# A change to a kernel

A Trainium2 kernel in raw Bass. Each change is traced through the code before it is run; then its result is given, and at the end why.

## The inputs

The reference program's inputs, by name, type and shape:

~~~text
x: float32 [8, 512, 256]
ctx_1024: float32 [8, 512, 256]
mask_BxS2_bf1: bool [8, 512]
L0_attn_W_q: float32 [256, 256]
L0_attn_W_k: float32 [256, 256]
L0_attn_W_v: float32 [256, 256]
L0_attn_W_g: float32 [256, 256]
L0_attn_W_o: float32 [256, 256]
L0_attn_log_decay: float32 [256]
L0_xattn_Wq: float32 [256, 1024]
L0_xattn_bq: float32 [1024]
L0_xattn_Wk: float32 [256, 1024]
L0_xattn_bk: float32 [1024]
L0_xattn_Wv: float32 [256, 1024]
L0_xattn_bv: float32 [1024]
L0_xattn_Wo: float32 [1024, 256]
L0_xattn_bo: float32 [256]
L0_ffn_fast_b: float32 [16, 16]
L0_ffn_w_fc: float32 [1024, 256]
L0_ffn_w_proj: float32 [256, 1024]
L0_ffn_u: float32 [1024, 16]
L0_ffn_v: float32 [16, 256]
L0_ffn_gate: float32 []
~~~

## The kernel

This version passes the check below. Parts that the changes do not touch are left out, as marked.

~~~python
from contextlib import ExitStack
import concourse.bass as bass
from concourse import mybir
ACT = mybir.ActivationFunctionType
ALU = mybir.AluOpType
AX = mybir.AxisListType
F32 = mybir.dt.float32
F32R = mybir.dt.float32r
BF16 = mybir.dt.bfloat16
U8 = mybir.dt.uint8
P = 128
B, T, D = 8, 512, 256
DK = D // P
NT = T // P
CHUNK = 32
HEADS, DH = 16, 64
HD = HEADS * DH
PAIRS = HEADS // 2
HALF = PAIRS // 2
HID = 1024
HK = HID // P
# ... lines 22 to 24 left out
LOWEST = -3e38
SCALE = DH ** -0.5
def split_matmul(pe, out, terms):
    n = len(terms)
    for i, (lh, ll, rh, rl) in enumerate(terms):
        pe.matmul(out, lh, rh, start=(i == 0), stop=False)
        pe.matmul(out, lh, rl, start=False, stop=False)
        mm = pe.matmul(out, ll, rh, start=False, stop=(i == n - 1))
    return mm
def full_matmul(pe, out, terms):
    for i, (l, r) in enumerate(terms):
        mm = pe.matmul(out, l, r, start=(i == 0), stop=(i == len(terms) - 1))
    return mm
def f32(ap):
    return ap.bitcast(F32)
# ... lines 40 to 46 left out
def decoder_layer(nc, a, out):
    x1_dram = nc.dram_tensor("x1_scratch", [D, B * T], F32, kind="Internal").ap()
    y2_dram = nc.dram_tensor("y2_scratch", [D, B * T], F32, kind="Internal").ap()
    with ExitStack() as whole:
        def sb(ctx, name, shape, dt):
            return ctx.enter_context(nc.sbuf_tensor(name, shape, dt))
        def sem(name):
            return whole.enter_context(nc.semaphore(name))
# ... lines 55 to 66 left out
        ps = whole.enter_context(nc.psum_tensor("ps", [P, 8, T], F32))
# ... lines 68 to 70 left out
        with ExitStack() as attention:
# ... lines 72 to 75 left out
            c["wo"] = sb(attention, "wo", [P, PAIRS, D], F32)
            with ExitStack() as ctx:
                la = linear_attention_phase(block, ctx, sb, sem, a, c, ps, x1_dram)
            with ExitStack() as ctx:
                ca = cross_attention_phase(block, ctx, sb, sem, a, c, ps, x1_dram, y2_dram, la, f)
        ffn_phase(block, f, ca, c, sem, y2_dram, out)
class Tail:
    pass
class FeedForward:
    RH = 4
    def __init__(self, ctx, sb, named_sem, c, ps):
        def sem(name):
            return named_sem("c_" + name)
        def sems(*names):
            return [sem(n) for n in names]
        self.c = c
# ... lines 92 to 100 stand in the diff
        self.sq2_sum, self.sq3_sum = (sb(ctx, n, [P, T], F32) for n in ("sq2_sum", "sq3_sum"))
        self.x_hi, self.x_lo = (sb(ctx, "cx_" + n, [P, 2, DK, T], F32R) for n in ("hi", "lo"))
        self.dev3, self.x3 = (sb(ctx, n, [P, DK, T], F32) for n in ("dev3", "x3"))
        self.est3, self.inv3, self.rs3 = (sb(ctx, n + "3", [P, T], F32) for n in ("est", "inv", "rs"))
        sb(ctx, "attention_tail", [P, 18 * T], F32)
# ... lines 106 to 111 stand in the diff
            "sq2_out", "sq2_sum_out", "var2_ps", "est2_out", "rs2_out", "x2_out", "x_split")
        self.h_ps, self.relu_out, self.hi_out, self.rr_out, self.lo_out, self.p_ps, self.y3_out = sems(
            "h_ps", "relu_out", "hi_out", "rr_out", "lo_out", "p_ps", "y3_out")
        self.HIDDEN = [ps[:, i, :] for i in (5, 6, 1, 2)]
# ... lines 116 to 122 stand in the diff
        for k in range(DK):
            act.activation(self.w_hi[:, k], self.c["wfc"][:, k], ACT.Copy).then_inc(self.w_round, 1)
    def weights_lo(self, dve, k):
        dve.wait_ge(self.w_round, k + 1)
        dve.tensor_tensor(self.w_lo[:, k], self.c["wfc"][:, k], f32(self.w_hi[:, k]), ALU.subtract).then_inc(
            self.w_split, 1)
    def ternary(self, pool):
        pool.tensor_copy(self.tern[:], self.c["tern"][:]).then_inc(self.tern_out, 1)
    def norm2_square(self, act, b, par):
        if par:
            act.wait_ge(self.y_in[1], 8 * (b - 1) + 16)
        else:
            act.wait_ge(self.y_in[0], 8 * b + 16)
        if not (isinstance(b, int) and b == 0):
            act.wait_ge(self.sq2_sum_out, b)
        act.activation(self.sq2[:], self.y2[:, par], ACT.Square).then_inc(self.sq2_out, 1)
    def norm_root(self, act, stat, norm, var_ps, est_out, rs_out, b, first):
        est, inv = norm
        act.wait_ge(var_ps, b + 1)
        if not first:
            act.wait_ge(rs_out, 2 * b)
        act.activation(inv[:], stat, ACT.Ln, bias=self.c["eps"][:, 0:1]).then_inc(est_out, 1)
        act.wait_ge(est_out, 3 * b + 1)
# ... lines 146 to 151 stand in the diff
        dve.wait_ge(self.sq2_out, b + 1)
        if not first:
            dve.wait_ge(self.var2_ps, b)
        dve.tensor_tensor(self.sq2_sum[:], self.sq2[:, 0], self.sq2[:, 1], ALU.add).then_inc(self.sq2_sum_out, 1)
    def var2_first(self, pe):
        pe.wait_ge(self.sq2_sum_out, 1)
        pe.matmul(self.STAT2_FIRST, self.c["mean_w"][:], self.sq2_sum[:], start=True, stop=True).then_inc(
            self.var2_ps, 1)
    def inverse_root(self, dve, stat, norm, est_out, rs_out, b):
        est, inv, rs = norm
        dve.wait_ge(est_out, 3 * b + 3)
        dve.scalar_tensor_tensor(out=rs[:], in0=stat, scalar=self.c["eps"][:, 0:1], in1=inv[:], op0=ALU.add,
                                 op1=ALU.mult).then_inc(rs_out, 1)
        dve.wait_ge(rs_out, 2 * b + 1)
# ... lines 166 to 184 stand in the diff
    la = Tail()
    wfc = sb(ctx, "wfc_raw", [P, DK, HID], F32)
# ... lines 187 to 198 left out
    w_hi["WoT"] = sb(ctx, "WoT_l0_hi", [P, DK, D], F32R)
    w_lo["WoT"] = sb(ctx, "WoT_l0_lo", [P, DK, D], F32R)
# ... lines 201 to 206 left out
    v = sb(ctx, "v_tok", [P, NT, D], F32)
# ... lines 208 to 235 left out
    v_ps, v_out, s_ps, s_out = sem("v_ps"), sem("v_out"), sem("s_ps"), sem("s_out")
    o_ps, gate_used, og_split = sem("o_ps"), sem("gate_used"), sem("og_split")
    y_ps, y_out = sem("y_ps"), sem("y_out")
    y_sum_out, sq_sum_out = sem("y_sum_out"), sem("sq_sum_out")
    mean_ps, dev_out, sq_out, var_ps = sem("mean_ps"), sem("dev_out"), sem("sq_out"), sem("var_ps")
    est_out, rs_out, x1_out, stored = sem("est_out"), sem("rs_out"), sem("x1_out"), sem("stored")
# ... lines 242 to 246 left out
    QO, G, VY, S, ST = ps[:, 0:2, :], ps[:, 2:4, :], ps[:, 4:6, :], ps[:, 6, :], ps[:, 7, :]
# ... lines 248 to 288 left out
        la.store_last = store_last
    @block.gpsimd
    def _(pool):
# ... lines 292 to 312 left out
        for k in range(DK):
            rows = slice(k * HK // DK, (k + 1) * HK // DK)
# ... lines 315 to 318 left out
    def _(act):
# ... lines 320 to 337 left out
        def values(b):
            for n in range(2):
                act.wait_ge(v_ps, 2 * b + n + 1)
                act.activation(v[:, 2 * n:2 * n + 2], VY[:, n].rearrange("p (t n) -> p t n", n=D),
                               ACT.Copy).then_inc(v_out, 1)
            if not (isinstance(b, int) and b == 0):
                act.preload_act_table_set("natural_log_exp_and_others")
# ... lines 345 to 369 left out
        la.square_last = lambda: square(B - 1)
        la.deviation_last = lambda: deviation(B - 1)
    @block.vector
    def _(dve):
# ... lines 374 to 424 left out
        def sum_squares(b):
            dve.wait_ge(sq_out, b + 1)
            dve.wait_ge(mean_ps, b + 1)
            dve.tensor_tensor(tile_sum[:], sq[:, 0], sq[:, 1], ALU.add).then_inc(sq_sum_out, 1)
        def subtract_mean(b):
            dve.wait_ge(mean_ps, b + 1)
            dve.wait_ge(y_out, 2 * b + 2)
            if not (isinstance(b, int) and b == 0):
                dve.wait_ge(x1_out, b)
            mean = ST.rearrange("p (o t) -> p o t", o=1).to_broadcast([P, DK, T])
            dve.tensor_tensor(dev[:], y[:], mean, ALU.subtract).then_inc(dev_out, 1)
# ... lines 436 to 442 left out
        def normalise(b):
            dve.wait_ge(est_out, 3 * b + 3)
            if not (isinstance(b, int) and b == 0):
                dve.wait_ge(x1_out, b)
            dve.scalar_tensor_tensor(out=rs[:], in0=ST, scalar=c["eps"][:, 0:1], in1=inv[:], op0=ALU.add,
                                     op1=ALU.mult).then_inc(rs_out, 1)
            dve.wait_ge(rs_out, 2 * b + 1)
            dve.scalar_tensor_tensor(out=rs[:], in0=rs[:], scalar=-3.0, in1=est[:], op0=ALU.add,
                                     op1=ALU.mult).then_inc(rs_out, 1)
            dve.wait_ge(rs_out, 2 * b + 2)
            if not (isinstance(b, int) and b == 0):
                dve.wait_ge(stored, 16 * b)
            dve.scalar_tensor_tensor(out=x1[:], in0=dev[:], scalar=-0.5,
                                     in1=rs[:].rearrange("p (o t) -> p o t", o=1).to_broadcast([P, DK, T]),
                                     op0=ALU.mult, op1=ALU.mult).then_inc(x1_out, 1)
# ... lines 458 to 486 left out
        def compare_out(k):
            rows = slice(k * HK // DK, (k + 1) * HK // DK)
# ... lines 489 to 492 left out
            dve.scalar_tensor_tensor(out=wpr[:, rows], in0=bounds, scalar=-0.5, in1=wpr[:, rows],
                                     op0=ALU.mult, op1=ALU.is_gt).then_inc(f_below, 1)
        def step(b, par, last):
# ... lines 496 to 506 left out
            if not last:
                normalise(b - 1)
# ... lines 509 to 515 left out
        dve.tensor_tensor(scale[:], wabs[:, 0], wabs[:, 1], ALU.add).then_inc(f_sum, 1)
        gated(0)
        dve.wait_ge(f_mid_ps, 1)
        dve.tensor_copy(mid[:], ST[0:RANK, 0:D]).then_inc(f_mid, 1)
        dve.wait_ge(f_abs, 2)
        dve.tensor_reduce(psc[:], wabs[:].rearrange("p k (j n) -> p n (k j)", n=D), AX.X, ALU.add).then_inc(f_sum, 1)
        for b in range(1, B):
# ... lines 523 to 532 stand in the diff
        pe.wait_ge(qk_in, 32)
        for m in range(DK):
            mm = full_matmul(pe, ps[:, 0, m * D:(m + 1) * D],
                             [(raw["Wq"][:, k, m * P:(m + 1) * P], raw["Wk"][:, k, :]) for k in range(DK)])
        mm.then_inc(m_ps, 1)
        def project(bank, w, r_hi, r_lo, m):
            return split_matmul(pe, bank, [(w_hi[w][:, k, m * P:(m + 1) * P], w_lo[w][:, k, m * P:(m + 1) * P],
                                            r_hi[:, k], r_lo[:, k]) for k in range(DK)])
        def queries(b, par):
            if not (isinstance(b, int) and b == 0):
                pe.wait_ge(gate_used, b)
            for m in range(DK):
                project(QO[:, m], "M", x_hi[:, par], x_lo[:, par], m).then_inc(qm_ps, 1)
        def outputs(b):
            pe.wait_ge(og_split, 2 * b + 2)
            pe.wait_ge(v_out, 2 * b + 2)
            for m in range(DK):
                project(VY[:, m], "WoT", og_hi, og_lo, m).then_inc(y_ps, 1)
        def gates(b, par):
            pe.wait_ge(x_split, 2 * b + 2)
            if not (isinstance(b, int) and b == 0):
                pe.wait_ge(g_out, b)
            for m in range(DK):
                mm = project(G[:, m], "WgT", x_hi[:, par], x_lo[:, par], m)
            mm.then_inc(g_ps, 1)
# ... lines 558 to 565 left out
        def values(b, par, tiles):
            if not (isinstance(b, int) and b == 0):
                pe.wait_ge(y_out, 2 * b)
            vb = VY.rearrange("p a (t n) -> p (a t) n", n=D)
            for t in tiles:
                mm = full_matmul(pe, vb[:, t], [(x[:, par, k, t * P:(t + 1) * P], wv[:, k, :]) for k in range(DK)])
                if t % 2:
                    mm.then_inc(v_ps, 1)
        def scores(b, par):
# ... lines 575 to 577 left out
            for t in range(NT):
                tok = slice(t * P, (t + 1) * P)
                mm = full_matmul(pe, S[:, tok], [(x[:, par, k, tok], qm[:, k, tok]) for k in range(DK)])
            mm.then_inc(s_ps, 1)
        def attend(b):
            pe.wait_ge(s_out, b + 1)
            pe.wait_ge(v_out, 2 * b + 2)
            for m in range(DK):
                for t in range(NT):
                    mm = pe.matmul(QO[:, m, t * P:(t + 1) * P], v[:, t, m * P:(m + 1) * P], s[:, t],
# ... lines 588 to 597 left out
        def step(b, par):
# ... lines 599 to 614 left out
        def scale_means():
# ... lines 616 to 621 left out
            for m in range(DK):
                mm = pe.matmul(S[:, D + 2 * m:D + 2 * m + 2], psc[:, m * P:(m + 1) * P], c["ones_w"][:, 0:2],
                               start=True, stop=True)
            mm.then_inc(f_ps, 1)
        def low_rank(k):
            pe.wait_ge(v_out, 2 * k + 6)
            for n in range(2):
                mm = pe.matmul(VY[:, n], mid[:, k * P:(k + 1) * P], uT[:, n * T:(n + 1) * T], start=True, stop=True)
# ... lines 630 to 639 left out
        la.outputs_last = lambda: outputs(B - 1)
        la.mean_last = lambda: mean(B - 1)
        la.variance_last = lambda: variance(B - 1)
    la.raw_in, la.vec_in, la.f_step, la.stored, la.stage_split = raw_in, vec_in, f_step, stored, stage_split
    la.qm_ps, la.g_out, la.s_out, la.gate_used, la.y_out, la.rs_out = qm_ps, g_out, s_out, gate_used, y_out, rs_out
    return la
def cross_attention_phase(block, ctx, sb, named_sem, a, c, ps, x1_dram, y2_dram, la, f):
    def sem(name):
        return named_sem("b_" + name)
    ca = Tail()
# ... lines 650 to 653 left out
    wo_hi, wo_lo = (sb(ctx, "wo_" + n, [P, PAIRS, D], F32R) for n in ("hi", "lo"))
# ... lines 655 to 659 left out
    junk = sb(ctx, "junk", [P, 2, 2, T], BF16)
# ... lines 661 to 663 left out
    q_hi, q_lo, k_hi, k_lo = (sb(ctx, n, [P, 2, T], F32R) for n in ("q_hi", "q_lo", "k_hi", "k_lo"))
    mask_u8 = sb(ctx, "mask_u8", [P, T], U8)
    mask = sb(ctx, "mask", [P, T], F32)
    mcol_u8 = sb(ctx, "mcol_u8", [P, NT], U8)
    mcol = sb(ctx, "mcol", [P, NT], F32)
    nmx = sb(ctx, "nmx", [P, NT, P], F32R)
    ones_r = sb(ctx, "ones_r", [P, P], F32R)
    wo = c["wo"]
    wo_sum, bo = sb(ctx, "wo_sum", [P, PAIRS], F32), sb(ctx, "bo_centred", [P, DK], F32)
    x_in, ctx_in, mask_in, mcol_in, res_in = (sem(n) for n in ("x_in", "ctx_in", "mask_in", "mcol_in", "res_in"))
    consts, mask_done, mcol_out = sem("consts"), sem("mask_done"), sem("mcol_out")
    x_rounded, x_split, c_rounded, c_split = sem("x_rounded"), sem("x_split"), sem("c_rounded"), sem("c_split")
    q_ps, q_hi_out, q_lo_out = sem("q_ps"), sem("q_hi_out"), sem("q_lo_out")
    k_ps, k_hi_out, k_lo_out = sem("k_ps"), sem("k_hi_out"), sem("k_lo_out")
    smax_ps, nm_out, row_ps, row_out = sem("smax_ps"), sem("nm_out"), sem("row_ps"), sem("row_out")
    st_ps, exp_out, pv_ps, pvc_out, acc_out = sem("st_ps"), sem("exp_out"), sem("pv_ps"), sem("pvc_out"), sem("acc_out")
    den_ps, log_out, recip0_out = sem("den_ps"), sem("log_out"), sem("recip0_out")
    wo_split = sem("wo_split")
    wo_centred, bo_ps, bo_centred = sem("wo_centred"), sem("bo_ps"), sem("bo_centred")
    newton, norm_out, att_hi_out, att_out = sem("newton"), sem("norm_out"), sem("att_hi_out"), sem("att_out")
    v_ps, v_out, o_ps, o_out, stored = sem("v_ps"), sem("v_out"), sem("o_ps"), sem("o_out"), sem("stored")
    OWN = (slice(0, DH), slice(DH, P))
# ... lines 686 to 691 stand in the diff
    def per_pair(b, p):
        return b * PAIRS + p
    @block.sync
    def _(sp):
        def load_masks(b):
            sp.dma_start(mask_u8[:], row_of(a["mask"], b).partition_broadcast(P)).then_inc(mask_in, 16)
            cols = a["mask_cols"][b] if isinstance(b, int) else \
                a["mask_cols"][bass.ds(b, 1)].rearrange("b p k -> (b p) k")
            sp.dma_start(mcol_u8[:], cols).then_inc(mcol_in, 16)
        def next_load(b):
# ... lines 702 to 705 left out
            sp.wait_ge(mask_done, b)
# ... lines 707 to 733 left out
    def _(pool):
        def add_key_tiles(g, par, kt, first):
            total = acc[:, par]
            pool.wait_ge(exp_out, 4 * g + kt + 1)
            if kt == 1:
                if not first:
                    pool.wait_ge(den_ps, g - 1)
                pool.tensor_tensor(total, prob[:, 0], prob[:, 1], ALU.add).then_inc(acc_out, 1)
            else:
                pool.wait_ge(acc_out, 3 * g + kt - 1)
                pool.tensor_tensor(total, total, prob[:, kt], ALU.add).then_inc(acc_out, 1)
        def split_x(b):
            pool.wait_ge(x_rounded, b + 1)
            pool.tensor_tensor(x_lo[:], raw_x, f32(x_hi[:]), ALU.subtract).then_inc(x_split, 1)
# ... lines 748 to 759 stand in the diff
                add_key_tiles(g, p % 2, 1, first and p < 2)
                if p == PAIRS - 2 and not last:
                    split_x(b + 1)
                add_key_tiles(g, p % 2, 2, False)
# ... lines 764 to 769 stand in the diff
        pool.memset(f32(nmx[:]), 0.0).then_inc(consts, 1)
        pool.memset(f32(ones_r[:]), 1.0).then_inc(consts, 1)
        pool.wait_ge(la.raw_in, 32)
        pool.tensor_copy(c_hi[:], raw_c).then_inc(c_rounded, 1)
# ... lines 774 to 780 stand in the diff
        batch(B - 1, False, True)
    @block.scalar
    def _(act):
# ... lines 784 to 793 left out
        def values_copied(g, par, first):
# ... lines 795 to 797 left out
            act.activation(pvc[:, par], PV, ACT.Copy).then_inc(pvc_out, 1)
# ... lines 799 to 815 left out
        def keys_hi(g, p, bank=KEY):
            act.wait_ge(k_ps, g + 1)
            act.activation(k_hi[:, p % 2], bank, ACT.Identity, bias=c["bk"][:, p:p + 1]).then_inc(k_hi_out, 1)
        def queries_hi(g, p, bank=QUERY):
            act.wait_ge(q_ps, g + 1)
            act.activation(q_hi[:, p % 2], bank, ACT.Identity, bias=c["bq"][:, p:p + 1]).then_inc(q_hi_out, 1)
        def values_out(b, tiles):
            for i in tiles:
                kt, n = divmod(i, 2)
                act.wait_ge(v_ps, 8 * b + i + 1)
                act.activation(v[:, kt, n * T:(n + 1) * T], VAL[i % 2], ACT.Copy).then_inc(v_out, 1)
        def round_x(b):
            act.wait_ge(x_in, 16 * b)
            act.wait_ge(q_ps, PAIRS * b)
            act.activation(x_hi[:], raw_x, ACT.Copy).then_inc(x_rounded, 1)
        def round_c(b):
            act.wait_ge(ctx_in, 16 * b)
            act.wait_ge(k_ps, PAIRS * b)
            act.activation(c_hi[:], raw_c, ACT.Copy).then_inc(c_rounded, 1)
        def batch(b, first, last):
            for p in range(PAIRS):
                g = per_pair(b, p)
                head = first and p == 0
                nxt = not (last and p == PAIRS - 1)
                nxt2 = not (last and p >= PAIRS - 2)
                p2 = (p + 2) % PAIRS
                for i in range(NT):
                    exps(b, g, i, head)
                if p == PAIRS - 2 and not last:
# ... lines 845 to 850 stand in the diff
                    reciprocal_estimate(g - 1, first and p == 1)
                values_copied(g, p % 2, first and p < 2)
# ... lines 853 to 855 left out
                    act.wait_ge(la.stored, 16 * B)
                if p > 0:
# ... lines 858 to 865 stand in the diff
                        round_c(b + 1)
                    queries_hi(g + 2, p2)
                if p == PAIRS - 1 and not last:
                    act.wait_ge(pv_ps, PAIRS * (b + 1))
                    values_out(b + 1, range(2 * NT))
        act.wait_ge(la.vec_in, 16 * 5)
        act.wait_ge(la.f_step, 3 * DK + DK)
        for g in range(2):
            keys_hi(g, g, FIRST_KEY[g])
        for g in range(2):
            queries_hi(g, g, FIRST_QUERY[g])
# ... lines 877 to 886 left out
        def last_reciprocal():
            reciprocal_estimate(PAIRS * B - 1, False)
        def last_attended():
            attended_hi(B - 1, PAIRS * B - 1, PAIRS - 1, False)
        ca.last_reciprocal_estimate, ca.last_attended_hi = last_reciprocal, last_attended
    @block.vector
    def _(dve):
        tiles_scored = dve.alloc_register("tiles_scored")
        def prepare_mask(b, first):
            dve.wait_ge(mask_in, 16 * b + 16)
            if not first:
                dve.wait_ge(nm_out, 8 * PAIRS * b)
            dve.tensor_scalar(mask[:], mask_u8[:], 1.0, -MASKED, ALU.subtract, ALU.mult).then_inc(mask_done, 1)
        def prepare_mask_columns(b, first):
# ... lines 901 to 903 left out
            dve.tensor_scalar(mcol[:], mcol_u8[:], 1.0, -MASKED, ALU.subtract, ALU.mult).then_inc(mcol_out, 1)
        def negated_maxima(b, g, p):
            if p == 0:
                dve.wait_ge(mask_done, b + 1)
            for t in range(NT):
                if isinstance(b, int):
                    dve.wait_ge(smax_ps, NT * g + t + 1)
                else:
                    dve.wait_ge(smax_ps, tiles_scored)
                    dve.reg_add(tiles_scored, tiles_scored, 1)
# ... lines 914 to 919 stand in the diff
            dve.wait_ge(newton, 2 * g + 1)
            dve.scalar_tensor_tensor(out=DEN, in0=DEN, scalar=2.0, in1=recip0[:], op0=ALU.subtract,
                                     op1=ALU.mult).then_inc(newton, 1)
        def normalise(g, p):
            dve.wait_ge(newton, 2 * g + 2)
            dve.wait_ge(pvc_out, g + 1)
            dve.scalar_tensor_tensor(out=DEN, in0=pvc[:, p % 2], scalar=-1.0, in1=DEN, op0=ALU.mult,
                                     op1=ALU.mult).then_inc(norm_out, 1)
        def attended_lo(g, p):
            dve.wait_ge(att_hi_out, g + 1)
            dve.scalar_tensor_tensor(out=att_lo[:, p % HALF], in0=DEN, scalar=c["bv"][:, p:p + 1],
                                     in1=f32(att_hi[:, p % HALF]), op0=ALU.add, op1=ALU.subtract).then_inc(att_out, 1)
        def keys_lo(g, p, bank=KEY):
            dve.wait_ge(k_hi_out, g + 1)
            dve.scalar_tensor_tensor(out=k_lo[:, p % 2], in0=bank, scalar=c["bk"][:, p:p + 1],
                                     in1=f32(k_hi[:, p % 2]), op0=ALU.add, op1=ALU.subtract).then_inc(k_lo_out, 1)
        def queries_lo(g, p, bank=QUERY):
            dve.wait_ge(q_hi_out, g + 1)
            dve.scalar_tensor_tensor(out=q_lo[:, p % 2], in0=bank, scalar=c["bq"][:, p:p + 1],
                                     in1=f32(q_hi[:, p % 2]), op0=ALU.add, op1=ALU.subtract).then_inc(q_lo_out, 1)
        def projected_out(b, half, first):
            if half == 0:
# ... lines 942 to 946 left out
            for m in range(DK):
                dve.wait_ge(o_ps, DK * (2 * b + half) + m + 1)
                if half == 0:
                    dve.scalar_tensor_tensor(out=y2[:, m], in0=OUT[m], scalar=bo[:, m:m + 1],
                                             in1=x_res[:, m], op0=ALU.add, op1=ALU.add).then_inc(o_out, 1)
                else:
                    dve.tensor_tensor(y2[:, m], OUT[m], y2[:, m], ALU.add).then_inc(o_out, 1)
        def batch(b, first, last):
            for p in range(PAIRS):
                g = per_pair(b, p)
                nxt = not (last and p == PAIRS - 1)
                nxt2 = not (last and p >= PAIRS - 2)
                p2 = (p + 2) % PAIRS
                pn, bn = (p + 1, b) if p < PAIRS - 1 else (0, b + 1)
                if nxt:
                    negated_maxima(bn, g + 1, pn)
                if p == PAIRS - 2 and not last:
# ... lines 964 to 971 stand in the diff
                    attended_lo(g - 1, (p - 1) % PAIRS)
# ... lines 973 to 987 stand in the diff
        la.finish_y_last()
        la.normalise(B - 2)
        for g in range(2):
# ... lines 991 to 1007 stand in the diff
            batch(b, False, False)
        batch(B - 1, False, True)
        def last_reciprocal():
            reciprocal(PAIRS * B - 1)
            normalise(PAIRS * B - 1, PAIRS - 1)
        ca.last_reciprocal = last_reciprocal
        ca.last_attended_lo = lambda: attended_lo(PAIRS * B - 1, PAIRS - 1)
        ca.last_projected = lambda: projected_out(B - 1, 1, False)
    @block.tensor
    def _(pe):
        def heads(bank, w, r_hi, r_lo, p):
            cols = slice(p * P, (p + 1) * P)
# ... lines 1020 to 1029 left out
        def key_scores(g, p, kt):
            par, cols, banks = p % 2, slice(kt * P, (kt + 1) * P), SCORE[kt % 2]
            if kt == 0:
                pe.wait_ge(k_lo_out, g + 1)
                pe.wait_ge(q_lo_out, g + 1)
                pe.wait_ge(row_out, g + 1)
            for n, (l, r) in enumerate(((k_hi, q_hi), (k_lo, q_hi), (k_hi, q_lo))):
                for h in range(2):
                    pe.matmul(banks[:, h], l[OWN[h], par, cols], r[OWN[h], par], start=(n == 0), stop=False)
            for h in range(2):
                mm = pe.matmul(banks[:, h], ones_r[OWN[h], :], shift[OWN[h], :], start=False, stop=True)
            mm.then_inc(st_ps, 1)
        def max_scores(g, p, t):
            par, toks = p % 2, slice(t * P, (t + 1) * P)
# ... lines 1044 to 1049 stand in the diff
                mm = pe.matmul(ROW[:, t * P:(t + 1) * P], nmx[:, t, :], c["ident"][:], start=True, stop=True)
            mm.then_inc(row_ps, 1)
        def weighted_values(g, p, tiles):
            for kt in tiles:
                if kt == 0:
                    pe.wait_ge(exp_out, 4 * g + 3)
                for h in range(2):
                    cols = slice((2 * p + h) * DH, (2 * p + h + 1) * DH)
                    mm = pe.matmul(PV[OWN[h], :], v[:, kt, cols], prob[:, kt, h, :],
                                   start=(kt == 0), stop=(kt == NT - 1))
            if tiles[-1] == NT - 1:
                mm.then_inc(pv_ps, 1)
        def sums(g, par):
            pe.wait_ge(acc_out, 3 * g + 3)
            for h in range(2):
                mm = pe.matmul(DEN[OWN[h], :], c["ones_w"][:, 0:DH], acc[:, par, h, :], start=True, stop=True)
            mm.then_inc(den_ps, 1)
        def values(b, tiles):
            for i in tiles:
                kt, n = divmod(i, 2)
                if i >= 2:
                    pe.wait_ge(v_out, 8 * b + i - 1)
                split_matmul(pe, VAL[i % 2], [
                    (c_hi[:, k, kt * P:(kt + 1) * P], c_lo[:, k, kt * P:(kt + 1) * P],
                     c["wv_hi"][:, k, n * T:(n + 1) * T], c["wv_lo"][:, k, n * T:(n + 1) * T])
# ... lines 1075 to 1081 stand in the diff
                for i in range(HALF):
                    p = HALF * half + i
                    if m == 0 and i == HALF - 1:
                        pe.wait_ge(att_out, PAIRS * b + p + 1)
                    pe.matmul(OUT[m], wo_hi[:, p, cols], att_hi[:, i], start=(i == 0), stop=False)
                    pe.matmul(OUT[m], wo_lo[:, p, cols], att_hi[:, i], start=False, stop=False)
                    mm = pe.matmul(OUT[m], wo_hi[:, p, cols], att_lo[:, i], start=False, stop=(i == HALF - 1))
                mm.then_inc(o_ps, 1)
        def batch(b, first, last):
            for p in range(PAIRS):
                g = per_pair(b, p)
                head = first and p == 0
                nxt = not (last and p == PAIRS - 1)
                nxt2 = not (last and p >= PAIRS - 2)
# ... lines 1096 to 1099 left out
                if nxt:
                    pe.wait_ge(q_hi_out, g + 2)
                    if p == 0:
                        pe.wait_ge(v_out, 8 * b + 8)
                    if p == 1 and not first:
                        pe.wait_ge(o_out, 2 * DK * b - 1)
                    if p == HALF + 1:
                        pe.wait_ge(o_out, 2 * DK * b + 1)
                    max_scores(g + 1, pn, 0)
# ... lines 1109 to 1116 stand in the diff
                    if p == 1 and not first:
                        pe.wait_ge(o_out, 2 * DK * b)
                    if p == HALF + 1:
                        pe.wait_ge(o_out, 2 * DK * b + DK)
                    max_scores(g + 1, pn, 1)
                pe.wait_ge(exp_out, 4 * g + 1)
                key_scores(g, p, 2)
                if nxt:
                    pe.wait_ge(nm_out, 8 * g + 10)
                    max_scores(g + 1, pn, 2)
                pe.wait_ge(exp_out, 4 * g + 2)
                key_scores(g, p, 3)
                if nxt:
                    pe.wait_ge(nm_out, 8 * g + 12)
# ... lines 1131 to 1149 stand in the diff
                    values(b + 1, range(2 * NT))
        pe.wait_ge(la.stage_split, 2 * 2 * DK * 3)
        pe.wait_ge(la.g_out, B)
        for g in range(2):
            keys(0, g, g, FIRST_KEY[g])
        la.outputs_last()
        pe.wait_ge(la.s_out, B)
        for g in range(2):
            queries(0, g, g, FIRST_QUERY[g])
        pe.wait_ge(la.vec_in, 16 * 5)
# ... lines 1160 to 1183 stand in the diff
        batch(B - 1, False, True)
        def last_sums():
            pe.wait_ge(att_out, PAIRS * B - 1)
            sums(PAIRS * B - 1, 1)
        ca.last_sums = last_sums
        ca.last_project = lambda: project(B - 1, 1, False)
    ca.acc_out, ca.pvc_out, ca.o_out, ca.stored, ca.exp_out = acc_out, pvc_out, o_out, stored, exp_out
    return ca
def ffn_phase(block, f, ca, c, named_sem, y2_dram, out):
    def sem(name):
        return named_sem("c_" + name)
# ... lines 1195 to 1197 left out
    pscale, RH, HIDDEN, OUT, STAT2, STAT3 = c["pscale"], f.RH, f.HIDDEN, f.OUT, f.STAT2, f.STAT3
    r, rr, h_hi, h_lo = f.r, f.rr, f.h_hi, f.h_lo
    y3, dev3, sq3, x3, y3_sum, sq3_sum = f.y3, f.dev3, f.sq3, f.x3, f.y3_sum, f.sq3_sum
    @block.sync
    def _(sp):
        def load(b):
            sp.wait_ge(f.x2_out, b - 1)
            sp.wait_ge(ca.stored, 16 * b + 16)
# ... lines 1206 to 1217 left out
    def _(pool):
        def batch(b, first):
            for i in range(HK):
# ... lines 1221 to 1224 left out
                pool.tensor_tensor(rr[:, n, :], r[:, n, :], r[:, n, :], ALU.mult).then_inc(f.rr_out, 1)
# ... lines 1226 to 1229 left out
    def _(act):
        def norm3_root(b, first):
            f.norm_root(act, STAT3, (f.est3, f.inv3), var3_ps, est3_out, rs3_out, b, first)
        def hidden(b, i, first):
            n = HK * b + i
            act.wait_ge(f.h_ps, n + 1)
            if not (first and i < RH):
                act.wait_ge(f.rr_out, n - RH + 1)
            act.activation(r[:, i % RH, :], HIDDEN[i % RH], ACT.Relu).then_inc(f.relu_out, 1)
            act.wait_ge(f.relu_out, n + 1)
            if i == 0 and not first:
                act.wait_ge(f.p_ps, 2 * b)
            act.activation(h_hi[:, i, :], r[:, i % RH, :], ACT.Square).then_inc(f.hi_out, 1)
# ... lines 1243 to 1259 stand in the diff
            if not first:
                norm3_root(b - 1, second)
# ... lines 1262 to 1271 left out
    def _(dve):
        def sum_y3(b, first):
# ... lines 1274 to 1276 left out
            dve.tensor_tensor(y3_sum[:], y3[:, 0], y3[:, 1], ALU.add).then_inc(y3_sum_out, 1)
        def sum_squares3(b, first):
            dve.wait_ge(dev3_out, b + 1)
            dve.tensor_tensor(sq3[:], dev3[:], dev3[:], ALU.mult).then_inc(sq3_out, 1)
# ... lines 1281 to 1283 left out
            dve.tensor_tensor(sq3_sum[:], sq3[:, 0], sq3[:, 1], ALU.add).then_inc(sq3_sum_out, 1)
        def hidden_lo(b, i):
# ... lines 1286 to 1288 left out
            dve.tensor_tensor(h_lo[:, i, :], rr[:, i % RH, :], f32(h_hi[:, i, :]), ALU.subtract).then_inc(f.lo_out, 1)
        def residual(b, par, first):
            for m in range(DK):
# ... lines 1292 to 1294 left out
                dve.scalar_tensor_tensor(out=y3[:, m], in0=OUT[m], scalar=pscale[:, m:m + 1],
                                         in1=f.x2[:, par, m], op0=ALU.mult, op1=ALU.add).then_inc(f.y3_out, 1)
        def deviate3(b, first):
# ... lines 1298 to 1300 left out
            dve.tensor_tensor(dev3[:], y3[:], STAT3.rearrange("p (o t) -> p o t", o=1).to_broadcast([P, DK, T]),
                              ALU.subtract).then_inc(dev3_out, 1)
        def normalise3(b, first):
# ... lines 1304 to 1306 left out
            dve.scalar_tensor_tensor(out=x3[:], in0=dev3[:], scalar=-0.5, in1=f.both(f.rs3), op0=ALU.mult,
                                     op1=ALU.mult).then_inc(x3_out, 1)
        def batch(b, par, first, second, last):
            if not first:
# ... lines 1311 to 1328 stand in the diff
            if first:
                ca.last_projected()
            for i in (6, 7):
                hidden_lo(b, i)
            if not last:
                f.normalise2(dve, b + 1, 1 - par)
# ... lines 1335 to 1349 left out
    def _(pe):
        def var2(b):
            pe.wait_ge(f.sq2_sum_out, b + 1)
            pe.wait_ge(f.rs2_out, 2 * b)
            pe.matmul(STAT2, c["mean_w"][:], f.sq2_sum[:], start=True, stop=True).then_inc(f.var2_ps, 1)
        def mean3(b, first):
# ... lines 1356 to 1358 left out
            pe.matmul(STAT3, c["mean_w"][:], y3_sum[:], start=True, stop=True).then_inc(mean3_ps, 1)
# ... lines 1360 to 1362 left out
        def hidden(b, par, i, first):
            if i == 0:
                pe.wait_ge(f.x_split, 2 * b + 2)
            if not (first and i < RH):
                pe.wait_ge(f.relu_out, HK * b + i - RH + 1)
            cols = slice(i * P, (i + 1) * P)
            split_matmul(pe, HIDDEN[i % RH], [(f.w_hi[:, k, cols], f.w_lo[:, k, cols], f.x_hi[:, par, k],
                                               f.x_lo[:, par, k]) for k in range(DK)]).then_inc(f.h_ps, 1)
        def project(b, m, tiles):
            for k in tiles:
                pe.wait_ge(f.lo_out, HK * b + k + 1)
                w = f.tern[:, k, m * P:(m + 1) * P]
                pe.matmul(OUT[m], w, h_hi[:, k, :], start=(k == 0), stop=False)
                mm = pe.matmul(OUT[m], w, h_lo[:, k, :], start=False, stop=(k == HK - 1))
# ... lines 1377 to 1387 stand in the diff
                hidden(b, par, i, first)
            if first:
                ca.last_project()
                pe.wait_ge(ca.pvc_out, PAIRS * B)
            if not last:
                var2(b + 1)
            for i in (6, 7):
                hidden(b, par, i, first)
            if first:
                pe.wait_ge(ca.o_out, 2 * DK * B)
            else:
                pe.wait_ge(f.y3_out, 2 * b)
            project(b, 0, range(0, 6))
            if not first:
                var3(b - 1)
            project(b, 0, (6, 7))
            project(b, 1, range(HK))
# ... lines 1405 to 1450 left out
~~~

## The check

Each version is built for the chip and then run in the instruction-level simulator with its race detector on. The run must end, and the outputs must be finite and agree with the reference within bounds. A version can fail by a data race, a semaphore race, a deadlock, NaN or inf, wrong values, a read of memory that it has not written, or a refusal by the build. The simulator fills memory that was never written with NaN and refuses most reads of bytes that still belong to an earlier tile.

## Change 1, to the kernel above

~~~diff
--- before.py
+++ after.py
@@ -92,9 +92,9 @@
         self.w_hi = sb(ctx, "wfc_hi", [P, DK, HID], F32R)
         self.w_lo = sb(ctx, "wfc_lo", [P, DK, HID], F32R)
         self.tern = sb(ctx, "tern_r", [P, HK, D], F32R)
+        self.y3, self.sq3 = (sb(ctx, n, [P, DK, T], F32) for n in ("y3", "sq3"))
+        self.x2 = sb(ctx, "x2", [P, 2, DK, T], F32)
         self.est2, self.inv2, self.rs2 = (sb(ctx, n + "2", [P, T], F32) for n in ("est", "inv", "rs"))
-        self.x2 = sb(ctx, "x2", [P, 2, DK, T], F32)
-        self.y3, self.sq3 = (sb(ctx, n, [P, DK, T], F32) for n in ("y3", "sq3"))
         self.y3_sum = sb(ctx, "y3_sum", [P, T], F32)
         self.y2 = sb(ctx, "y2_c", [P, 2, DK, T], F32)
         self.sq2 = sb(ctx, "sq2", [P, DK, T], F32)
@@ -106,6 +106,8 @@
         self.r = sb(ctx, "relu", [P, self.RH, T], F32)
         self.rr = sb(ctx, "relu2", [P, self.RH, T], F32)
         self.h_hi, self.h_lo = (sb(ctx, "h_" + n, [P, HK, T], F32R) for n in ("hi", "lo"))
+        self.var2 = self.y3_sum
+        self.var2_out = sem("var2_out")
         self.y_in = sems("y_in_even", "y_in_odd")
         self.stored, self.w_round, self.w_split, self.tern_out = sems("stored", "w_round", "w_split", "tern_out")
         self.sq2_out, self.sq2_sum_out, self.var2_ps, self.est2_out, self.rs2_out, self.x2_out, self.x_split = sems(
@@ -116,7 +118,7 @@
         self.STAT2_FIRST, self.STAT2, self.STAT3 = ps[:, 2, :], ps[:, 0, :], ps[:, 3, :]
         self.OUT = (ps[:, 4, :], ps[:, 7, :])
     def stat2(self, b):
-        return self.STAT2_FIRST if isinstance(b, int) and b == 0 else self.STAT2
+        return self.var2[:] if isinstance(b, int) and b == 0 else self.STAT2
     def both(self, tile):
         return tile[:].rearrange("p (o t) -> p o t", o=1).to_broadcast([P, DK, T])
     def weights_hi(self, act):
@@ -146,6 +148,11 @@
         act.activation(est[:], inv[:], ACT.Exp, scale=-0.5).then_inc(est_out, 1)
         act.wait_ge(est_out, 3 * b + 2)
         act.activation(inv[:], est[:], ACT.Square).then_inc(est_out, 1)
+    def norm2_first(self, act):
+        act.wait_ge(self.var2_ps, 1)
+        act.activation(self.var2[:], self.STAT2_FIRST, ACT.Copy).then_inc(self.var2_out, 1)
+        act.wait_ge(self.var2_out, 1)
+        self.norm2_root(act, 0, True)
     def norm2_root(self, act, b, first):
         self.norm_root(act, self.stat2(b), (self.est2, self.inv2), self.var2_ps, self.est2_out, self.rs2_out, b, first)
     def sum_squares2(self, dve, b, first):
@@ -166,19 +173,29 @@
         dve.scalar_tensor_tensor(out=rs[:], in0=rs[:], scalar=-3.0, in1=est[:], op0=ALU.add,
                                  op1=ALU.mult).then_inc(rs_out, 1)
         dve.wait_ge(rs_out, 2 * b + 2)
-    def normalise2(self, dve, b, par):
+    def root2(self, dve, b):
+        if isinstance(b, int) and b == 0:
+            dve.wait_ge(self.var2_out, 1)
         self.inverse_root(dve, self.stat2(b), (self.est2, self.inv2, self.rs2), self.est2_out, self.rs2_out, b)
+    def scale2(self, dve, b, par):
         if not (isinstance(b, int) and b < 2):
             dve.wait_ge(self.y3_out, 2 * b - 2)
         dve.scalar_tensor_tensor(out=self.x2[:, par], in0=self.y2[:, par], scalar=-0.5, in1=self.both(self.rs2),
                                  op0=ALU.mult, op1=ALU.mult).then_inc(self.x2_out, 1)
+    def split2_hi(self, dve, b, par):
         dve.wait_ge(self.x2_out, b + 1)
         if not (isinstance(b, int) and b < 2):
             dve.wait_ge(self.h_ps, HK * b - HK)
         dve.tensor_copy(self.x_hi[:, par], self.x2[:, par]).then_inc(self.x_split, 1)
+    def split2_lo(self, dve, b, par):
         dve.wait_ge(self.x_split, 2 * b + 1)
         dve.tensor_tensor(self.x_lo[:, par], self.x2[:, par], f32(self.x_hi[:, par]), ALU.subtract).then_inc(
             self.x_split, 1)
+    def normalise2(self, dve, b, par):
+        self.root2(dve, b)
+        self.scale2(dve, b, par)
+        self.split2_hi(dve, b, par)
+        self.split2_lo(dve, b, par)
 def linear_attention_phase(block, ctx, sb, named_sem, a, c, ps, x1_dram):
     def sem(name):
         return named_sem("a_" + name)
@@ -523,10 +540,8 @@
             step(b, b % 2, b == B - 1)
         la.normalise = normalise
         la.finish_y_last = lambda: finish_y(B - 1, 1)
-        def deviate_last():
-            subtract_mean(B - 1)
-            sum_squares(B - 1)
-        la.deviate_last = deviate_last
+        la.subtract_mean_last = lambda: subtract_mean(B - 1)
+        la.sum_squares_last = lambda: sum_squares(B - 1)
     @block.tensor
     def _(pe):
         pe.wait_ge(setup, 2)
@@ -686,6 +701,7 @@
     SCORE = (ps[:, 0:2, :], ps[:, 2:4, :])
     SMAX = (ps[:, 4:6, :], ps[:, 6:8, :])
     FIRST_KEY, FIRST_QUERY = (ps[:, 2, :], ps[:, 3, :]), (ps[:, 6, :], ps[:, 0, :])
+    FIRST_SMAX = (FIRST_KEY, FIRST_QUERY)
     PV, ROW, KEY, QUERY, DEN = ps[:, 0, :], ps[:, 1, :], ps[:, 2, :], ps[:, 6, :], ps[:, 3, :]
     VAL = (ps[:, 4, :], ps[:, 5, :])
     OUT = (ps[:, 4, :], ps[:, 7, :])
@@ -748,12 +764,12 @@
         def split_c(b):
             pool.wait_ge(c_rounded, b + 1)
             pool.tensor_tensor(c_lo[:], raw_c, f32(c_hi[:]), ALU.subtract).then_inc(c_split, 1)
-        def split_output_weight():
+        def split_output_weight(n):
+            rows = slice(n * HALF, n * HALF + HALF)
             pool.wait_ge(wo_centred, 2)
-            pool.wait_ge(la.y_out, 2 * B)
-            pool.tensor_copy(wo_hi[:], wo[:]).then_inc(wo_split, 1)
-            pool.wait_ge(wo_split, 1)
-            pool.tensor_tensor(wo_lo[:], wo[:], f32(wo_hi[:]), ALU.subtract).then_inc(wo_split, 1)
+            pool.tensor_copy(wo_hi[:, rows], wo[:, rows]).then_inc(wo_split, 1)
+            pool.wait_ge(wo_split, 2 * n + 1)
+            pool.tensor_tensor(wo_lo[:, rows], wo[:, rows], f32(wo_hi[:, rows]), ALU.subtract).then_inc(wo_split, 1)
         def batch(b, first, last):
             for p in range(PAIRS):
                 g = per_pair(b, p)
@@ -764,6 +780,10 @@
                 add_key_tiles(g, p % 2, 3, False)
                 if p == PAIRS - 3 and not last:
                     split_c(b + 1)
+                if first and p == 2:
+                    split_output_weight(0)
+                if first and p == HALF:
+                    split_output_weight(1)
                 if last and p == PAIRS - 2:
                     pool.wait_ge(q_ps, PAIRS * B)
                     f.ternary(pool)
@@ -774,7 +794,6 @@
         split_c(0)
         pool.tensor_copy(x_hi[:], raw_x).then_inc(x_rounded, 1)
         split_x(0)
-        split_output_weight()
         batch(0, True, False)
         with pool.Fori(1, B - 1) as b:
             batch(b, False, False)
@@ -845,6 +864,8 @@
                     round_x(b + 1)
                 if last and p == HALF - 2:
                     f.norm2_square(act, 0, 0)
+                if last and p == HALF - 1:
+                    f.norm2_first(act)
                 if last and p == PAIRS - 2:
                     f.weights_hi(act)
                 if not head:
@@ -858,8 +879,6 @@
                     attended_hi(b, g - 1, p - 1, first)
                 elif not first:
                     attended_hi(b - 1, g - 1, PAIRS - 1, False)
-                if last and p == PAIRS - 2:
-                    f.norm2_root(act, 0, True)
                 if nxt2:
                     keys_hi(g + 2, p2)
                     if p == PAIRS - 3 and not last:
@@ -914,6 +933,19 @@
                 for h in range(2):
                     dve.tensor_tensor_reduce(junk[:, t % 2, h], SMAX[t % 2][:, h], mask[:], -1.0, -LOWEST, ALU.add,
                                              ALU.min, nmx[:, t, h * DH:h * DH + 1]).then_inc(nm_out, 1)
+        def first_maxima(t):
+            dve.wait_ge(smax_ps, t + 1)
+            for h in range(2):
+                dve.tensor_tensor_reduce(junk[:, t % 2, h], FIRST_SMAX[t % 2][h], mask[:], -1.0, -LOWEST, ALU.add,
+                                         ALU.min, nmx[:, t, h * DH:h * DH + 1]).then_inc(nm_out, 1)
+        def centre_output_weight(step):
+            if step == 0:
+                dve.tensor_reduce(wo_sum[:], wo[:], AX.X, ALU.add).then_inc(wo_centred, 1)
+            else:
+                dve.wait_ge(wo_centred, 1)
+                means = wo_sum[:].rearrange("p (k o) -> p k o", o=1).to_broadcast([P, PAIRS, D])
+                dve.scalar_tensor_tensor(out=wo[:], in0=means, scalar=-1.0 / D, in1=wo[:], op0=ALU.mult,
+                                         op1=ALU.add).then_inc(wo_centred, 1)
         def reciprocal(g):
             dve.wait_ge(recip0_out, g + 1)
             dve.tensor_tensor(DEN, DEN, recip0[:], ALU.mult).then_inc(newton, 1)
@@ -964,8 +996,6 @@
                     prepare_mask(b + 1, False)
                 if p == PAIRS - 1 and not last:
                     prepare_mask_columns(b + 1, False)
-                if last and p == PAIRS - 2:
-                    f.weights_lo(dve, 0)
                 if not (first and p == 0):
                     reciprocal(g - 1)
                     normalise(g - 1, (p - 1) % PAIRS)
@@ -973,15 +1003,24 @@
                 if nxt2:
                     keys_lo(g + 2, p2)
                     queries_lo(g + 2, p2)
+                if first and p < 2:
+                    centre_output_weight(p)
                 if p == 0 and not first:
                     projected_out(b - 1, 1, False)
                 if p == HALF:
                     projected_out(b, 0, first)
                 if last and p == HALF - 2:
                     f.sum_squares2(dve, 0, True)
+                if last and p == HALF - 1:
+                    f.root2(dve, 0)
+                if last and p == HALF + 1:
+                    f.scale2(dve, 0, 0)
                 if last and p == PAIRS - 2:
+                    f.split2_hi(dve, 0, 0)
+                    f.split2_lo(dve, 0, 0)
+                    f.weights_lo(dve, 0)
+                if last and p == PAIRS - 1:
                     f.weights_lo(dve, 1)
-                    f.normalise2(dve, 0, 0)
         dve.wait_ge(la.vec_in, 16 * 5)
         for g in range(2):
             keys_lo(g, g, FIRST_KEY[g])
@@ -991,17 +1030,18 @@
             queries_lo(g, g, FIRST_QUERY[g])
         prepare_mask(0, True)
         prepare_mask_columns(0, True)
-        la.deviate_last()
-        dve.tensor_reduce(wo_sum[:], wo[:], AX.X, ALU.add).then_inc(wo_centred, 1)
-        la.normalise(B - 1)
-        dve.wait_ge(wo_centred, 1)
-        dve.scalar_tensor_tensor(out=wo[:], in0=wo_sum[:].rearrange("p (k o) -> p k o", o=1).to_broadcast([P, PAIRS, D]),
-                                 scalar=-1.0 / D, in1=wo[:], op0=ALU.mult, op1=ALU.add).then_inc(wo_centred, 1)
+        dve.wait_ge(mask_done, 1)
+        dve.wait_ge(consts, 2)
+        first_maxima(0)
+        first_maxima(1)
+        la.subtract_mean_last()
+        first_maxima(2)
+        la.sum_squares_last()
+        first_maxima(3)
         dve.wait_ge(bo_ps, 1)
         dve.tensor_tensor(bo[:], c["bo"][:], ps[:, 1, 0:1].to_broadcast([P, DK]), ALU.subtract).then_inc(bo_centred, 1)
         dve.wait_ge(bo_centred, 1)
-        dve.wait_ge(consts, 2)
-        negated_maxima(0, 0, 0)
+        la.normalise(B - 1)
         batch(0, True, False)
         dve.reg_mov(tiles_scored, NT * (per_pair(1, 0) + 1) + 1)
         with dve.Fori(1, B - 1) as b:
@@ -1044,6 +1084,11 @@
             for h in range(2):
                 mm = pe.matmul(SMAX[t % 2][:, h], q_hi[OWN[h], par, toks], k_hi[OWN[h], par], start=True, stop=True)
             mm.then_inc(smax_ps, 1)
+        def first_max_scores(t):
+            toks = slice(t * P, (t + 1) * P)
+            for h in range(2):
+                mm = pe.matmul(FIRST_SMAX[t % 2][h], q_hi[OWN[h], 0, toks], k_hi[OWN[h], 0], start=True, stop=True)
+            mm.then_inc(smax_ps, 1)
         def maxima_to_row(g):
             pe.wait_ge(nm_out, 8 * g + 8)
             for t in range(NT):
@@ -1075,7 +1120,7 @@
                     for k in range(DK)]).then_inc(v_ps, 1)
         def project(b, half, first):
             if first:
-                pe.wait_ge(wo_split, 2)
+                pe.wait_ge(wo_split, 2 * half + 2)
             pe.wait_ge(att_out, PAIRS * b + HALF * half + HALF - 1)
             for m in range(DK):
                 cols = slice(m * P, (m + 1) * P)
@@ -1109,8 +1154,6 @@
                     pe.wait_ge(k_lo_out, g + 2)
                 if not (first and p < 2):
                     pe.wait_ge(att_out, g - 1)
-                if last and p == PAIRS - 1:
-                    pe.wait_ge(f.rs2_out, 1)
                 key_scores(g, p, 1)
                 if nxt:
                     pe.wait_ge(q_lo_out, g + 2)
@@ -1131,19 +1174,21 @@
                     max_scores(g + 1, pn, 3)
                 weighted_values(g, p, (0, 1))
                 pe.wait_ge(exp_out, 4 * g + 4)
+                if last and p == HALF - 1:
+                    f.var2_first(pe)
                 if not head:
                     sums(g - 1, (p + 1) % 2)
                 weighted_values(g, p, (2, 3))
-                if last and p == PAIRS - 2:
-                    f.var2_first(pe)
                 if nxt:
                     maxima_to_row(g + 1)
                 if nxt2:
                     b2 = b if p < PAIRS - 2 else b + 1
+                    if last and p == HALF - 1:
+                        pe.wait_ge(f.var2_out, 1)
                     keys(b2, g + 2, p2)
                     queries(b2, g + 2, p2)
                 if p == 0 and not first:
-                    project(b - 1, 1, False)
+                    project(b - 1, 1, True)
                 if p == HALF:
                     project(b, 0, first)
                 if p == PAIRS - 1 and not last:
@@ -1160,24 +1205,26 @@
         for m in range(DK):
             mm = pe.matmul(ps[:, 1, 0:1], c["mean_w"][:], c["bo"][:, m:m + 1], start=(m == 0), stop=(m == DK - 1))
         mm.then_inc(bo_ps, 1)
+        pe.wait_ge(k_lo_out, 2)
+        pe.wait_ge(q_hi_out, 1)
+        first_max_scores(0)
+        pe.wait_ge(q_lo_out, 2)
+        first_max_scores(1)
         pe.wait_ge(la.y_out, 2 * B)
         values(0, (0, 1))
         la.mean_last()
-        values(0, (2, 3, 4))
+        values(0, (2, 3))
+        pe.wait_ge(nm_out, 2)
+        first_max_scores(2)
+        values(0, (4,))
+        pe.wait_ge(nm_out, 4)
+        first_max_scores(3)
         la.variance_last()
-        values(0, (5, 6, 7))
-        pe.wait_ge(v_out, 8)
-        pe.wait_ge(q_lo_out, 2)
-        pe.wait_ge(k_lo_out, 2)
-        for t in range(NT):
-            if t == 1:
-                pe.wait_ge(la.rs_out, 2 * B - 1)
-            if t > 1:
-                pe.wait_ge(nm_out, 2 * t - 2)
-            max_scores(0, 0, t)
-        pe.wait_ge(consts, 2)
+        values(0, (5, 6))
         pe.wait_ge(bo_centred, 1)
         maxima_to_row(0)
+        values(0, (7,))
+        pe.wait_ge(la.rs_out, 2 * B - 1)
         batch(0, True, False)
         with pe.Fori(1, B - 1) as b:
             batch(b, False, False)
@@ -1243,17 +1290,16 @@
         def batch(b, par, first, second, last):
             if first:
                 act.wait_ge(ca.acc_out, 3 * PAIRS * B)
-            for i in (0, 1, 2):
-                hidden(b, i, first)
+            hidden(b, 0, first)
             if first:
                 ca.last_reciprocal_estimate()
-            if not last:
-                f.norm2_square(act, b + 1, 1 - par)
-            for i in (3, 4):
+            for i in (1, 2):
                 hidden(b, i, first)
             if first:
                 ca.last_attended_hi()
-            for i in (5, 6, 7):
+            if not last:
+                f.norm2_square(act, b + 1, 1 - par)
+            for i in (3, 4, 5, 6, 7):
                 hidden(b, i, first)
             if not last:
                 f.norm2_root(act, b + 1, False)
@@ -1311,18 +1357,18 @@
                 residual(b - 1, 1 - par, second)
                 sum_y3(b - 1, second)
             hidden_lo(b, 0)
+            if first:
+                ca.last_reciprocal()
             hidden_lo(b, 1)
             hidden_lo(b, 2)
             if first:
-                ca.last_reciprocal()
+                ca.last_attended_lo()
             if not last:
                 f.sum_squares2(dve, b + 1, False)
             hidden_lo(b, 3)
             if not first:
                 deviate3(b - 1, second)
             hidden_lo(b, 4)
-            if first:
-                ca.last_attended_lo()
             hidden_lo(b, 5)
             if not first:
                 sum_squares3(b - 1, second)
@@ -1377,11 +1423,11 @@
             if tiles[-1] == HK - 1:
                 mm.then_inc(f.p_ps, 1)
         def batch(b, par, first, second, last):
-            for i in (0, 1, 2):
-                hidden(b, par, i, first)
+            hidden(b, par, 0, first)
             if first:
                 ca.last_sums()
-            hidden(b, par, 3, first)
+            for i in (1, 2, 3):
+                hidden(b, par, i, first)
             if not first:
                 mean3(b - 1, second)
             for i in (4, 5):
~~~

### Trace

1. The diff in order.
- FeedForward: y3, sq3, x2 move ahead of est2/inv2/rs2. `var2` aliases y3_sum, with a new semaphore `var2_out`.
- `stat2(0)` becomes SBUF var2. `norm2_first` copies bank 2 to var2. normalise2 splits into four parts.
- The la `deviate_last` becomes two lambdas. `FIRST_SMAX` names banks (2,3) and (6,0).
- The wo split moves into Pool batch 0 in halves, and the la.y_out wait goes. wo centring moves into DVE batch 0, p = 0, 1.
- Last batch: norm2 moves to p = 3, scale2 to 5, the x split to 6; weights_lo moves to 6 and 7. PE var2_first moves to p = 3, and the rs2_out wait goes.
- Startup: the maxima of g = 0 interleave with the values and the la tail. `project(b - 1, 1, True)` waits on wo_split.
- FFN first batch: the last sums, reciprocal and attended work come earlier.

2. First max scores, banks 2 and 3. These held FIRST_KEY. Could PE overwrite keys still being read? PE executes `wait_ge(k_lo_out, 2)`; each keys_lo waits for k_hi_out, so both the ACT and DVE readers have finished. q_hi_out 1 covers q_hi[:, 0]. For t = 1, banks 6 and 0 held FIRST_QUERY, and `wait_ge(q_lo_out, 2)` covers both readers the same way. For t = 2, nm_out 2 frees banks 2 and 3; for t = 3, nm_out 4 frees 6 and 0. Each t gives two nm_out increments, so 2 and 4 are exact.

3. The other startup banks: values use 4 and 5, mean and variance use 7, the bias mean uses 1. maxima_to_row(0) writes bank 1 after bo_centred 1 and nm_out 8. Batch 0 then writes key_scores kt = 0 to banks 0 and 1: nm_out 8 covers the read of bank 0, row_out 1 the read of bank 1. SMAX at g = 1 takes banks 4 and 5 after `wait_ge(v_out, 8 * b + 8)` at p = 0. Bank 7 needs the DVE read of ST finished: normalise(B-1) posts rs_out 15 after that read, and PE waits `2 * B - 1` = 15 before the batch. ACT's Ln precedes est_out 3b+3, which that DVE step waits for.

4. Can the startup cycle? PE: max 0, 1; values 0, 1; mean; values 2, 3; nm_out 2; max 2; value 4; nm_out 4; max 3; variance; values 5, 6; row; value 7; rs_out. DVE: maxima 0, 1; subtract; maxima 2; sum squares; maxima 3; bo; normalise. Maxima 0 and 1 need only smax 1, 2, mask_done and consts. Subtract needs mean_ps, issued after values 0, 1. Maxima 2 needs value 3, hence v_out 2. sum_squares_last needs ACT's square, which needs dev_out, already issued. Variance follows sum_squares. Maxima 3 needs smax 4, which PE posts before variance. bo_centred no longer lies behind normalise, so the row does not wait for normalise. ACT's order is left out, but variance still stands between value 4 and value 5 as before, so that unchanged order is still served.

5. consts: PE's explicit wait goes. DVE waits consts 2 before maxima 0, and PE waits nm_out 8 before reading nmx; ones_r is read later still. The order is carried through DVE.

6. junk is now written before the la tail ends. Does it alias y, dev or sq of that tail? Their addresses are left out. The old order already wrote mask and the q/k splits before the tail's subtract, and v_tok is dead by then because finish_y_last follows outputs. No overlap is shown; this stays unknown.

7. wo. DVE at p = 0 sums and at p = 1 centres after wo_centred 1. Pool at p = 2 waits for 2, then posts wo_split 1, 2; at p = 4 it waits for 3 between and posts 3, 4. PE project(0, 0) at p = 4 waits 2 and reads rows 0 to 3 only; Pool writes rows 4 to 7 meanwhile, disjoint. project(0, 1) in batch 1 waits 4, later trips find it met, and last_project comes behind them on PE without a wait of its own. The lost la.y_out wait: Pool at p = 2 has passed exp_out of g = 0, which follows PE's `wait_ge(la.y_out, 2 * B)`. Pool's wait for DVE p = 1 needs nothing from Pool p = 2.

8. Last batch, p = 3. Bank 2 is SCORE[1], KEY and STAT2_FIRST. var2_first follows `wait_ge(exp_out, 4 * g + 4)`, so the kt = 3 exps have been read. DEN is bank 3, PV bank 0, ROW bank 1. The next writer of bank 2 is keys(g+2), after `wait_ge(self var2_out, 1)` in its f form, so ACT's copy is done. The dropped rs2_out wait guarded later readers of bank 2; they now read SBUF.

9. Cycle at p = 3? ACT finishes its exps, then waits var2_ps 1; PE needs sq2_sum_out 1 from DVE's p = 2, which needs ACT's p = 2 square. ACT does not need DVE's p = 3. DVE's root2 waits var2_out 1 and est_out 3, both given by norm2_first. Closed.

10. var2 aliasing y3_sum: the next writer is sum_y3(0) on DVE in FFN batch 1, after inverse_root, in which DVE waits for the rs_out that its own read of var2 posts; ACT's Ln read precedes est_out, awaited by DVE. For b of 1 or more stat2 is bank 0 as before.

11. Early writes into FFN space: do est2, rs2 and x2 land on live attention bytes? The reorder puts est2/inv2/rs2/y3_sum directly before y2 and sq2, which are already filled by p = 2. x2 is written at p = 5 after `queries_lo(g + 2, p2)` for g + 2 = 63, so the last projections from x and c are read by then. The base addresses are left out, so the fit is consistent but not provable.

12. FFN first batch. PE: hidden 0, sums, hidden 1 to 3. ACT: hidden 0, reciprocal estimate, hidden 1, 2, attended_hi. DVE: lo 0, reciprocal, lo 1, 2, attended_lo, sum_squares2(1). attended_hi needs norm_out, which needs only recip0_out and pvc_out. sq2_out 2 follows attended_hi on ACT, and DVE asks for it after attended_lo. PE's project asks att_out later. DEN bank 3 is no HIDDEN bank (5, 6, 1, 2). No cycle.

13. Operands: the new tensor ops run on DVE, ACT or Pool with SBUF operands, or PSUM on DVE and ACT only; the Trainium skill's PSUM page bars Pool alone among these, and Pool's pieces touch only wo. Each first max matmul fills exactly one 2 KiB bank.

14. Weighing: no fault is found in banks, counts or queue order. The riskiest access is the p = 3 write of bank 2, closed by exp_out 4g+4 before it and var2_out after it. Residual doubt lies in the unseen SBUF overlays of junk, est2 and x2. The forecast is a pass.

Verdict before the run: it passes the check (chance of passing: 75 in 100).

### Result

The version passed the check.

## Why change 1 passed

A near version failed with a data race:

~~~text
RaceCondition: Single-core race (core 0)
WRITE(q_hi) without proper synchronization with prior op READ(q_hi) which is PE instruction #535, but this WRITE is only synchronized with PE instructions through #526.
Prior Instruction I-3634 :  PE Matmult wait:S[b_k_lo_out]>=2 out=[dt.float32@ps_set+1024:[[4096, 128], [1, 512]]] in=[dt.float32r@k_hi_set:[[1024, 64], [1, 512]], dt.float32r@q_hi_set:[[1024, 64], [1, 128]]] start_tensor_calc=True stop_tensor_calc=True tile_size=(64, 128) tile_position=(0, 0) 
[cut]
~~~

From that version to this one:

~~~diff
--- before.py
+++ after.py
@@ -1207,4 +1207,5 @@
         mm.then_inc(bo_ps, 1)
         pe.wait_ge(k_lo_out, 2)
+        pe.wait_ge(q_hi_out, 1)
         first_max_scores(0)
         pe.wait_ge(q_lo_out, 2)
~~~

The place where it could most easily break is the first read of `q_hi`. `first_max_scores(0)` multiplies `q_hi[OWN[h], 0, toks]` by `k_hi[OWN[h], 0]`. ACT writes `q_hi[:, 0]` in `queries_hi(0, 0, FIRST_QUERY[0])`, which waits `q_ps` and then increments `q_hi_out`.

`pe.wait_ge(k_lo_out, 2)` does not cover that write. DVE's `keys_lo` waits only `k_hi_out`, and ACT issues both `keys_hi` before either `queries_hi`. The added `pe.wait_ge(q_hi_out, 1)` puts the write before the read. Before the change, `pe.wait_ge(q_lo_out, 2)` stood ahead of all first maxima; `queries_lo` waits `q_hi_out`, so it gave the same order.

The near version differs by that one line. Its message names a PE matmul with `wait:S[b_k_lo_out]>=2`, writing at `ps_set+1024` (bank 2) with `q_hi_set` as an operand: the h = 0 matmul of `first_max_scores(0)`. The reported WRITE(q_hi) was ordered only after PE #526, not after the read #535. The writer's instruction is cut off; it is likely `queries_hi(0)`, held only by `q_ps`.

The deciding rule comes from the code and message: a wait orders only what its increment follows. For t = 1, `pe.wait_ge(q_lo_out, 2)` suffices.

On a chip. No chip run of this version is shown, and a pass in the simulator leaves that open.

The trace in hindsight. Step 2 decided it: "q_hi_out 1 covers q_hi[:, 0]" closes exactly the pair that the near version left open, although step 14 ranks bank 2 at p = 3 as the riskiest access instead.

Step 12 is false in "needs only recip0_out and pvc_out": `normalise` waits `newton` at 2g + 2 and `pvc_out`, with `recip0_out` reached through `reciprocal`, and DVE issues `hidden_lo(b, 0)` first. The absence of a cycle still holds. Step 9 is false in "ACT does not need DVE's p = 3": ACT waits `var2_ps`, PE issues `var2_first` only after `pe.wait_ge(nm_out, 8 * g + 12)`, and DVE posts that count in its p = 3 `negated_maxima`; these stand ahead of `root2` in DVE's order, so there is still no cycle.

Recounted and right: nm_out 2 and 4, rs_out 15, wo_split 2 and 4, g + 2 = 63. Steps 4 (ACT's startup order, `square`), 6, 11 and 12 (`attended_hi`) rest partly on left-out lines; the pass settles the overlay doubts of 6 and 11 for the simulator alone.

To carry over. When a matmul is moved ahead of the wait that used to precede it, check each operand separately for a wait whose increment follows that operand's write, directly or through another engine's wait; a wait covering one operand need not cover the other.
